# A change to a kernel

A Trainium2 kernel in Tile for eight cores. Each change is traced through the code before it is run; then its result is given, and at the end why.

## The inputs

From the reference program:

~~~python
kernel_name = 'mk_xattn_ffn_d1_seqx_r4_e438a9'
~~~

The reference program's inputs, by name, type and shape, before any split over the cores:

~~~text
x: bfloat16 [8, 512, 256]
ctx_1024: bfloat16 [8, 512, 256]
L0_xattn_Wq: bfloat16 [256, 256]
L0_xattn_bq: bfloat16 [256]
L0_xattn_Wk: bfloat16 [256, 256]
L0_xattn_bk: bfloat16 [256]
L0_xattn_Wv: bfloat16 [256, 256]
L0_xattn_bv: bfloat16 [256]
L0_xattn_gamma: bfloat16 [256]
L0_xattn_beta: bfloat16 [256]
L0_ffn_gate_w: bfloat16 [8, 256]
L0_ffn_expert_w: bfloat16 [8, 256, 256]
~~~

## The kernel

This version passes the check below.

~~~python
from concourse import bass, mybir
BF = mybir.dt.bfloat16
F32 = mybir.dt.float32
I32 = mybir.dt.int32
U32 = mybir.dt.uint32
ALU = mybir.AluOpType
AF = mybir.ActivationFunctionType
ET = mybir.EngineType
def input_shard_spec():
    sp = (("core_a", "core_b", "hbm"), None, None)
    return {"x": sp, "ctx_1024": sp}
def kernel(tc, ins, outs):
    nc = tc.nc
    with (
        tc.sbuf_pool(name="const", bufs=1) as cp,
        tc.sbuf_pool(name="work", bufs=2) as wp,
        tc.sbuf_pool(name="ptile", bufs=8) as pp,
        tc.psum_pool(name="psum", bufs=1) as sp,
        tc.manual_schedule(),
    ):
        _body(tc, nc, ins, outs[0], cp, wp, pp, sp)
def _body(tc, nc, ins, out, cp, wp, pp, sp):
    x, ctx = ins["x"], ins["ctx_1024"]
    x_sb = cp.tile([128, 4, 256], BF, name="x_sb")
    ctxT = cp.tile([128, 2, 512], BF, name="ctxT")
    wk = cp.tile([128, 2, 256], BF, name="wk")
    wq = cp.tile([128, 2, 256], BF, name="wq")
    wvT = cp.tile([128, 2, 256], BF, name="wvT")
    weT = cp.tile([128, 2, 2048], BF, name="weT")
    rows = cp.tile([1, 2, 16, 2, 16], BF, name="rows")
    bvb = cp.tile([128, 256], BF, name="bvb")
    wkD = cp.tile([128, 2, 16, 2, 16], BF, name="wkD")
    wqD = cp.tile([128, 2, 16, 2, 16], BF, name="wqD")
    gb = cp.tile([128, 2, 256], BF, name="gb")
    gw = cp.tile([8, 256], BF, name="gw")
    xr = x[0].rearrange("(c p) f -> p c f", p=128)
    nc.sync.dma_start(out=x_sb[:, 0, :], in_=xr[:, 0, :])
    nc.scalar.dma_start(out=wk[:], in_=ins["L0_xattn_Wk"][:, :].rearrange("(b p) i -> p b i", p=128))
    nc.sync.dma_start_transpose(out=ctxT[:], in_=ctx[0])
    nc.scalar.dma_start(out=wq[:], in_=ins["L0_xattn_Wq"][:, :].rearrange("(b p) i -> p b i", p=128))
    nc.scalar.dma_start(out=x_sb[:, 1, :], in_=xr[:, 1, :])
    nc.sync.dma_start_transpose(out=wvT[:], in_=ins["L0_xattn_Wv"][:, :])
    nc.sync.dma_start_transpose(out=weT[:], in_=ins["L0_ffn_expert_w"][:, :, :].rearrange("e f h -> (e f) h"))
    one1 = cp.tile([128, 128], BF, name="one1")
    onesm = cp.tile([128, 512], BF, name="onesm")
    ident = cp.tile([128, 128], BF, name="ident")
    negI = cp.tile([128, 128], BF, name="negI")
    iota8 = cp.tile([128, 8], F32, name="iota8")
    iotai = cp.tile([128, 8], I32, name="iotai")
    V = cp.tile([128, 4, 16, 32], BF, name="V")
    xb = cp.tile([128, 4, 256], BF, name="xb")
    st1 = cp.tile([128, 4, 6], F32, name="st1")
    mv1 = cp.tile([128, 4, 2], F32, name="mv1")
    rs1 = cp.tile([128, 4], F32, name="rs1")
    xn = cp.tile([128, 4, 256], BF, name="xn")
    KT = cp.tile([128, 4, 512], BF, name="KT")
    QT = cp.tile([128, 4, 512], BF, name="QT")
    xnT = cp.tile([128, 2, 512], BF, name="xnT")
    biasc = cp.tile([128, 8], F32, name="biasc")
    gT = cp.tile([128, 2, 8], BF, name="gT")
    warm = cp.tile([1, 1], F32, name="warm")
    mhalf = cp.tile([128, 4], F32, name="mhalf")
    chk = cp.tile([128, 4], F32, name="chk")
    okc = cp.tile([128, 4], F32, name="okc")
    o3 = cp.tile([128, 258], BF, name="o3")
    everys = [cp.tile([128, 8, 258 if c == 3 else 256], BF, name="ev%d" % c) for c in range(4)]
    ev3 = everys[3]
    okm = cp.tile([128, 1], BF, name="okm")
    flag = cp.tile([1, 1], I32, name="flag")
    nc.vector.memset(one1[:], 1.0)
    nc.vector.memset(onesm[:], 1.0)
    nc.vector.memset(mhalf[:], -0.5)
    nc.scalar.activation(out=warm[:], in_=one1[0:1, 0:1], func=AF.Exp)
    nc.gpsimd.dma_start(out=rows[:, 0], in_=ins["L0_xattn_bk"][:].rearrange("(h d) -> h d", d=16).unsqueeze(1).to_broadcast([16, 2, 16]).unsqueeze(0))
    nc.gpsimd.dma_start(out=rows[:, 1], in_=ins["L0_xattn_bq"][:].rearrange("(h d) -> h d", d=16).unsqueeze(1).to_broadcast([16, 2, 16]).unsqueeze(0))
    nc.gpsimd.affine_select(out=ident[:], in_=one1[:], compare_op=ALU.is_equal, fill=0.0, base=0, pattern=[[-1, 128]], channel_multiplier=1)
    nc.gpsimd.dma_start(out=x_sb[:, 2:4, :], in_=xr[:, 2:4, :])
    nc.gpsimd.dma_start(out=bvb[:], in_=ins["L0_xattn_bv"][:].unsqueeze(0).to_broadcast([128, 256]))
    nc.vector.memset(V[:].rearrange("p a b c -> p (a b c)").bitcast(U32), 0)
    def rstd(dst, var):
        nc.vector.tensor_scalar_add(dst, var, 1e-5)
        nc.gpsimd.tensor_tensor(out=dst, in0=dst, in1=mhalf[:, 0 : dst.shape[1]], op=ALU.pow)
    def ln1a(cs):
        for c in cs:
            nc.vector.bn_stats(st1[:, c, :], x_sb[:, c, :])
        for c in cs:
            nc.vector.bn_aggr(mv1[:, c, :], st1[:, c, :])
        lo, hi = cs[0], cs[-1] + 1
        rstd(rs1[:, lo:hi], mv1[:, lo:hi, 1])
    def ln1b(c):
        nc.vector.tensor_scalar(out=xn[:, c, :], in0=x_sb[:, c, :], scalar1=mv1[:, c, 0:1], scalar2=rs1[:, c : c + 1], op0=ALU.subtract, op1=ALU.mult)
    def wdup(ps, dst, src, h0, h1, eng):
        n = (h1 - h0) * 32
        b0 = h0 // 8
        for kb in range(2):
            nc.tensor.matmul(
                ps[:, kb * n : (kb + 1) * n],
                lhsT=src[:, b0, kb * 128 : (kb + 1) * 128],
                rhs=ident[:, 16 * (h0 - 8 * b0) : 16 * (h1 - 8 * b0)].rearrange("p (h d) -> p h d", d=16).unsqueeze(2).to_broadcast([128, h1 - h0, 2, 16]),
                start=True, stop=True, skip_group_check=True,
            )
        if eng is None:
            return
        sv = ps[:, 0 : 2 * n].rearrange("p (k m) -> p k m", k=2)
        dv = dst[:, :, h0:h1].rearrange("p k h j d -> p k (h j d)")
        if eng == "act":
            nc.scalar.activation(out=dv, in_=sv, func=AF.Copy)
        else:
            nc.vector.tensor_copy(dv, sv)
    def bank(i, shape=(128, 512), dt=F32):
        return sp.tile(list(shape), dt, name="b%d" % i, offset=2048 * i)
    def wdev(ps, dst, c):
        nc.vector.tensor_copy(dst[:, :, 4 * c : 4 * c + 4].rearrange("p k h j d -> p k (h j d)"), ps[:, 0:256].rearrange("p (k m) -> p k m", k=2))
    def dup(ap, c):
        return ap[:, 4 * c : 4 * c + 4].rearrange("p h j d -> p (h j d)")
    def dummy(k, n=512, ps=None):
        ps = ps or bank(6)
        for _ in range(k):
            nc.tensor.matmul(ps[:, 0:n], lhsT=onesm[:, 0:128], rhs=onesm[:, 0:n], start=True, stop=True, skip_group_check=True)
    def biases(bps):
        for i in range(2):
            for c in range(4):
                j = 4 * i + c
                nc.tensor.matmul(bps[:, j : j + 1], lhsT=dup(rows[:, i], c), rhs=onesm[0:1, 0:1], start=True, stop=True, skip_group_check=True)
        nc.vector.tensor_copy(biasc[:], bps[:, 0:8])
    def xtr(b, cs):
        n = len(cs) * 128
        ps = bank(b, [128, 2, 256], BF)
        for i, c in enumerate(cs):
            for kb in range(2):
                nc.tensor.transpose(ps[:, kb, i * 128 : (i + 1) * 128], xn[:, c, kb * 128 : (kb + 1) * 128], ident[:])
        nc.vector.tensor_copy(xnT[:, :, cs[0] * 128 : (cs[-1] + 1) * 128], ps[:, :, 0:n])
    pairs = [(0, (0, 1, 2, 3), qq) for qq in range(4)]
    pairs += [(c, (2 * kp, 2 * kp + 1), qh) for c in range(1, 4) for qh in range(2) for kp in range(2)]
    NP = len(pairs)
    def qk(t, S, hls):
        c, kcs, qq = t
        w = 512 // len(kcs)
        for kk, kc in enumerate(kcs):
            for hl in hls:
                o = (hl % 2) * 512 + kk * w
                dst = S[hl // 2][:, o : o + w]
                src = QT[32 * hl : 32 * hl + 32, c, :]
                if c:
                    dst = dst.rearrange("p (q r) -> p q r", r=32)
                    src = src.rearrange("p (r q) -> p q r", q=16)[:, 8 * qq : 8 * qq + 8, :]
                else:
                    src = src[:, qq * 128 : (qq + 1) * 128]
                nc.tensor.matmul(dst, lhsT=KT[32 * hl : 32 * hl + 32, c, kc * 128 : (kc + 1) * 128], rhs=src, start=True, stop=True, skip_group_check=True, tile_position=(32 * hl, 0))
    ring = [0]
    def stile(j=None):
        if j is None:
            j = ring[0] = (ring[0] + 1) % 3
        return sp.tile([128, 1024], F32, name="S%d" % j, offset=4096 * j)
    def ex(S):
        P = pp.tile([128, 1024], BF, name="P")
        nc.scalar.activation(out=P[:], in_=S[:], func=AF.Exp, scale=0.5, bias=-24.0)
        return P
    def pv(acc, P, t):
        c, kcs, qq = t
        w = 512 // len(kcs)
        for kk, kc in enumerate(kcs):
            for hl in range(4):
                o = (hl % 2) * 512 + kk * w
                nc.tensor.matmul(acc[32 * hl : 32 * hl + 32, qq * w : (qq + 1) * w], lhsT=V[:, kc, 4 * c + hl, :], rhs=P[hl // 2][:, o : o + w], start=kc == 0, stop=kc == 3, tile_position=(0, 32 * hl), skip_group_check=True)
    def state(c):
        d = dict(
            zt=wp.tile([128, 16, 32], F32, name="zt%d" % c),
            rec=wp.tile([128, 16], F32, name="rec%d" % c),
            y=wp.tile([128, 256], BF, name="y%d" % c),
            s1=wp.tile([128, 12], F32, name="s1%d" % c),
            m1=wp.tile([128, 2], F32, name="m1%d" % c),
            r1=wp.tile([128, 1], F32, name="r1%d" % c),
            t=wp.tile([128, 256], F32, name="t%d" % c),
            x2=wp.tile([128, 256], BF, name="x2%d" % c),
            s2=wp.tile([128, 6], F32, name="s2%d" % c),
            m2=wp.tile([128, 2], F32, name="m2%d" % c),
            r2=wp.tile([128, 1], F32, name="r2%d" % c),
            sc=wp.tile([128, 8], F32, name="sc%d" % c),
            mx=wp.tile([128, 8], F32, name="mx%d" % c),
            ix=wp.tile([128, 8], U32, name="ix%d" % c),
            oh=wp.tile([128, 8], F32 if c >= 2 else BF, name="oh%d" % c),
            xT=wp.tile([128, 2, 128], BF, name="xT%d" % c),
            o=wp.tile([128, 256], BF, name="o%d" % c),
            sm=wp.tile([128, 1], BF, name="sm%d" % c),
            nt=wp.tile([128, 256], BF, name="nt%d" % c),
            h=wp.tile([128, 256], BF, name="h%d" % c),
            xs=wp.tile([128, 256], F32, name="xs%d" % c),
            gj=wp.tile([128, 16], F32, name="gj%d" % c),
        )
        return d
    def z1(c, d, acc, h):
        zt, rec = d["zt"], d["rec"]
        q = slice(8 * h, 8 * h + 8)
        if c == 0:
            if h == 0:
                nc.vector.transpose(zt[:], acc[:].rearrange("p (r q) -> p q r", q=16))
        else:
            nc.vector.transpose(zt[:, q, :], acc[:, 256 * h : 256 * h + 256].rearrange("p (q r) -> p q r", r=32))
        nc.vector.reciprocal(rec[:, q], zt[:, q, 16])
    def z2(c, d, h, eng):
        zt, rec, y = d["zt"], d["rec"], d["y"]
        q = slice(8 * h, 8 * h + 8)
        f = slice(128 * h, 128 * h + 128)
        eng.tensor_tensor(out=zt[:, q, 0:16], in0=zt[:, q, 0:16], in1=rec[:, q].unsqueeze(2).to_broadcast([128, 8, 16]), op=ALU.mult)
        eng.tensor_tensor(out=y[:, f].rearrange("p (q d) -> p q d", d=16), in0=zt[:, q, 0:16], in1=xn[:, c, f].rearrange("p (q d) -> p q d", d=16), op=ALU.add)
    def z3(d, h):
        nc.vector.bn_stats(d["s1"][:, 6 * h : 6 * h + 6], d["y"][:, 128 * h : 128 * h + 128])
    def stat1(d):
        nc.vector.bn_aggr(d["m1"][:], d["s1"][:])
        rstd(d["r1"][:], d["m1"][:, 1:2])
    def guard(c, d):
        nc.vector.scalar_tensor_tensor(out=d["gj"][:], in0=d["zt"][:, :, 16], scalar=d["m1"][:, 1:2], in1=d["rec"][:], op0=ALU.add, op1=ALU.add, accum_out=chk[:, c : c + 1])
    def guard_row():
        nc.vector.tensor_scalar(out=okc[:], in0=chk[:], scalar1=1e30, scalar2=None, op0=ALU.is_le)
        with nc.allow_low_precision(reason="0 or 1"):
            nc.vector.tensor_reduce(out=o3[:, 256:258], in_=okc[:].unsqueeze(1).to_broadcast([128, 2, 4]), axis=mybir.AxisListType.X, op=ALU.min)
    def x2_pool(c, d):
        nc.vector.tensor_scalar(out=d["nt"][:], in0=d["y"][:], scalar1=d["m1"][:, 0:1], scalar2=d["r1"][:], op0=ALU.subtract, op1=ALU.mult)
        nc.gpsimd.tensor_tensor(out=d["t"][:], in0=d["nt"][:], in1=gb[:, 0, :], op=ALU.mult)
        nc.gpsimd.tensor_tensor(out=d["x2"][:], in0=d["t"][:], in1=xb[:, c, :], op=ALU.add)
    def x2_t(d):
        nc.vector.scalar_tensor_tensor(out=d["t"][:], in0=d["y"][:], scalar=d["m1"][:, 0:1], in1=gb[:, 0, :], op0=ALU.subtract, op1=ALU.mult)
    def x2_dve(c, d, acc_sum):
        with nc.allow_low_precision(reason="row sum feeds a bf16 matmul operand"):
            nc.vector.scalar_tensor_tensor(out=d["x2"][:], in0=d["t"][:], scalar=d["r1"][:], in1=xb[:, c, :], op0=ALU.mult, op1=ALU.add, accum_out=d["sm"][:] if acc_sum else None)
    def stat2(d):
        nc.vector.bn_stats(d["s2"][:], d["x2"][:])
        nc.vector.bn_aggr(d["m2"][:], d["s2"][:])
        rstd(d["r2"][:], d["m2"][:, 1:2])
    def hnorm(d):
        nc.vector.tensor_scalar(out=d["h"][:], in0=d["x2"][:], scalar1=d["m2"][:, 0:1], scalar2=d["r2"][:], op0=ALU.subtract, op1=ALU.mult)
        nc.gpsimd.tensor_tensor(out=d["xs"][:], in0=d["x2"][:], in1=d["h"][:], op=ALU.add)
    def htr(d, b=7):
        tp = bank(b, [128, 2, 128], BF)
        for kb in range(2):
            nc.tensor.transpose(tp[:, kb, :], d["h"][:, kb * 128 : (kb + 1) * 128], ident[:])
        nc.vector.tensor_copy(d["xT"][:], tp[:])
    def gate(d, gps):
        gate_mm(d, gps)
        gate_dve(d, gps)
    def gate_mm(d, gps):
        for kb in range(2):
            nc.tensor.matmul(gps, lhsT=d["xT"][:, kb, :], rhs=gT[:, kb, :], start=kb == 0, stop=kb == 1, skip_group_check=True)
    def gate_dve(d, gps):
        nc.vector.tensor_copy(d["sc"][:], gps)
        nc.vector.max(d["mx"][:], d["sc"][:])
        nc.vector.max_index(d["ix"][:], d["mx"][:], d["sc"][:])
        nc.vector.tensor_scalar(out=d["oh"][:], in0=iota8[:], scalar1=d["ix"][:, 0:1], scalar2=None, op0=ALU.is_equal)
    def ohb_mm(d, es):
        if 0 in es:
            d["ohb"] = bank(7, [128, 8, 128], BF)
            d["xm"] = wp.tile([128, 2, 8, 128], BF, name="xm")
        for e in es:
            nc.tensor.transpose(d["ohb"][:, e, :], d["oh"][:, e : e + 1].to_broadcast([128, 128]), ident[:])
    def ohb_tt(d, n):
        for kb in range(2):
            nc.vector.tensor_tensor(
                out=d["xm"][:, kb, 4 * n : 4 * n + 4, :],
                in0=d["ohb"][:, 4 * n : 4 * n + 4, :],
                in1=d["xT"][:, kb, :].unsqueeze(1).to_broadcast([128, 4, 128]),
                op=ALU.mult,
            )
    def experts_m(d, es, b=7):
        if 0 in es:
            d["sel"] = bank(b)[:, 0:256]
        for e in es:
            for kb in range(2):
                nc.tensor.matmul(d["sel"], lhsT=d["xm"][:, kb, e, :], rhs=weT[:, kb, e * 256 : (e + 1) * 256], start=e == 0 and kb == 0, stop=e == 7 and kb == 1, skip_group_check=True)
    def out_h(d):
        nc.vector.tensor_tensor(out=d["o"][:], in0=d["sel"], in1=d["xs"][:], op=ALU.add)
    def exp_mm(d, n, e_):
        for kb in range(2):
            nc.tensor.matmul(e_, lhsT=d["xT"][:, kb, :], rhs=weT[:, kb, n * 512 : (n + 1) * 512], start=kb == 0, stop=kb == 1, skip_group_check=True)
    def exp_sel(d, n, e_, eng):
        tmp = d["tmp%d" % n] = wp.tile([128, 2, 256], BF, name="tmp%d" % n)
        if eng == "act":
            for i in range(2):
                e = 2 * n + i
                nc.scalar.activation(out=tmp[:, i, :], in_=e_[:, i * 256 : (i + 1) * 256], func=AF.Copy, scale=d["oh"][:, e : e + 1])
        else:
            nc.vector.tensor_tensor(out=tmp[:], in0=e_.rearrange("p (e f) -> p e f", e=2), in1=d["oh"][:, 2 * n : 2 * n + 2].unsqueeze(2).to_broadcast([128, 2, 256]), op=ALU.mult)
    def exp_acc(d, n, sel, start, stop):
        for i in range(2):
            nc.tensor.matmul(sel, lhsT=ident[:], rhs=d["tmp%d" % n][:, i, :], start=start and i == 0, stop=stop and i == 1, skip_group_check=True)
    def send(c, o, eng):
        ev = everys[c]
        cc.remote_dma_broadcast_einops(ev[:], o[:], remote_sem=cc.sems[c], repeat="R p f -> S p R f")
        cc.wait_inc(cc.sems[c], 16, acquire=[ev[:]])
        eng.dma_start(out=out[:, c * 128 : (c + 1) * 128, :].rearrange("r p f -> p r f"), in_=ev[:, :, 0:256])
    def wd(ps, dst, src, c, eng="dve"):
        wdup(ps, dst, src, 4 * c, 4 * c + 4, eng)
    def mbank():
        return bank(7)
    def kmm(i, c, ps, o=0, n=512):
        w, src = ((wkD, ctxT), (wqD, xnT))[i]
        for kb in range(2):
            nc.tensor.matmul(ps[:, 0:n], lhsT=dup(w[:, kb], c), rhs=src[:, kb, o : o + n], start=kb == 0, stop=kb == 1, skip_group_check=True)
    def kev(i, c, ps, o=0, n=512, eng="dve"):
        dst = (KT, QT)[i][:, c, o : o + n]
        bias = biasc[:, 4 * i + c : 4 * i + c + 1]
        if eng == "act":
            nc.scalar.activation(out=dst, in_=ps[:, 0:n], func=AF.Identity, bias=bias, scale=1.0)
        else:
            nc.vector.tensor_scalar(out=dst, in0=ps[:, 0:n], scalar1=bias, scalar2=None, op0=ALU.add)
    def vmm(kc, ps):
        for kb in range(2):
            nc.tensor.matmul(ps, lhsT=ctxT[:, kb, kc * 128 : (kc + 1) * 128], rhs=wvT[:, kb, :], start=kb == 0, stop=kb == 1, skip_group_check=True)
    def vev(kc, ps):
        nc.vector.tensor_tensor(out=V[:, kc, :, 0:16], in0=ps.rearrange("p (h d) -> p h d", h=16), in1=bvb[:].rearrange("p (h d) -> p h d", h=16), op=ALU.add)
    dummy(4)
    ln1a([0])
    wps = bank(4)
    wd(wps, wkD, wk, 0, "act")
    dummy(2)
    ln1b(0)
    biases(bank(7))
    nc.vector.bn_stats(st1[:, 1, :], x_sb[:, 1, :])
    xtr(3, [0])
    wps = bank(5)
    wd(wps, wqD, wq, 0, "act")
    b0, b1, b2 = bank(0), bank(1), bank(2)
    kmm(0, 0, b0, 0, 256)
    kev(0, 0, b0, 0, 256, "act")
    nc.vector.bn_stats(st1[:, 2, :], x_sb[:, 2, :])
    nc.vector.bn_aggr(mv1[:, 1, :], st1[:, 1, :])
    rstd(rs1[:, 1:2], mv1[:, 1:2, 1])
    kmm(0, 0, b1, 256, 256)
    kmm(1, 0, b2, 0, 128)
    kev(1, 0, b2, 0, 128)
    kev(0, 0, b1, 256, 256, "act")
    ln1b(1)
    S = [stile(0), stile(1)]
    qk(pairs[0], S, (0, 1))
    qk(pairs[0], S, (2, 3))
    nc.gpsimd.dma_start(out=gb[:, 0, :], in_=ins["L0_xattn_gamma"][:].unsqueeze(0).to_broadcast([128, 256]))
    nc.vector.bn_stats(st1[:, 3, :], x_sb[:, 3, :])
    for c in (2, 3):
        nc.vector.bn_aggr(mv1[:, c, :], st1[:, c, :])
    xtr(4, [1])
    rstd(rs1[:, 2:4], mv1[:, 2:4, 1])
    b5 = bank(5)
    dummy(2, 512, b5)
    kmm(1, 0, b5, 128, 128)
    kev(1, 0, b5, 128, 128)
    nc.gpsimd.dma_start(out=gb[:, 1, :], in_=ins["L0_xattn_beta"][:].unsqueeze(0).to_broadcast([128, 256]))
    dummy(2, 512)
    ln1b(2)
    ln1b(3)
    nc.gpsimd.dma_start(out=gw[:], in_=ins["L0_ffn_gate_w"][:, :])
    nc.gpsimd.iota(iotai[:], [[1, 8]], base=0, channel_multiplier=0)
    cctx = tc.collective(replica_groups=[list(range(8))], shared_outs=[e[:] for e in everys], sems=4)
    cc = cctx.__enter__()
    T = {}
    D = {}
    accs = {}
    Ps = {}
    def do_pv(k):
        c = pairs[k][0]
        if c not in accs:
            accs[c] = bank(6)
        pv(accs[c], Ps[k], pairs[k])
    def slot(n):
        if n == 0:
            T["wk"] = bank(7)
            wd(T["wk"], wkD, wk, 1, None)
            T["wq"] = bank(4)
            wd(T["wq"], wqD, wq, 1, None)
        elif n == 1:
            xtr(6, [2, 3])
            wdev(T["wk"], wkD, 1)
            T["m"] = bank(5)
            kmm(1, 0, T["m"], 256, 256)
            kev(1, 0, T["m"], 256, 256)
        elif n == 2:
            wdev(T["wq"], wqD, 1)
            T["k"] = bank(6)
            kmm(0, 1, T["k"])
        elif n == 3:
            kev(0, 1, T["k"])
            T["q"] = bank(7)
            kmm(1, 1, T["q"])
        elif n == 4:
            kev(1, 1, T["q"])
            T["v0"] = bank(4)
            vmm(0, T["v0"][:, 0:256])
            vmm(1, T["v0"][:, 256:512])
        elif n == 5:
            vev(0, T["v0"][:, 0:256])
            vev(1, T["v0"][:, 256:512])
            T["v1"] = bank(7)
            vmm(2, T["v1"][:, 0:256])
            vmm(3, T["v1"][:, 256:512])
            nc.vector.memset(V[:, :, :, 16:17], 1.0)
        elif n == 6:
            vev(2, T["v1"][:, 0:256])
            vev(3, T["v1"][:, 256:512])
            for c in range(4):
                nc.gpsimd.tensor_tensor(out=xb[:, c, :], in0=x_sb[:, c, :], in1=gb[:, 1, :], op=ALU.add)
        elif n == 7:
            do_pv(0)
            T["m"] = bank(7)
            wd(T["m"], wkD, wk, 2)
            nc.vector.tensor_copy(iota8[:], iotai[:])
            nc.vector.tensor_scalar(out=negI[:], in0=ident[:], scalar1=-1.0 / 256.0, scalar2=None, op0=ALU.mult)
        elif n == 8:
            do_pv(1)
            do_pv(2)
            T["m"] = bank(7)
            wd(T["m"], wqD, wq, 2)
        elif n == 9:
            do_pv(3)
            T["m"] = bank(7)
            kmm(0, 2, T["m"])
            kev(0, 2, T["m"])
        elif n == 10:
            d = D[0] = state(0)
            z1(0, d, accs[0], 0)
            z1(0, d, accs[0], 1)
            T["m"] = bank(7)
            kmm(1, 2, T["m"])
            kev(1, 2, T["m"])
            z2(0, d, 0, nc.gpsimd)
            z2(0, d, 1, nc.gpsimd)
        elif n == 11:
            do_pv(4)
        elif n == 12:
            T["m"] = bank(7)
            wd(T["m"], wkD, wk, 3)
            do_pv(5)
            z3(D[0], 0)
            z3(D[0], 1)
            stat1(D[0])
        elif n == 13:
            D[1] = state(1)
            z1(1, D[1], accs[1], 0)
            T["m"] = bank(7)
            wd(T["m"], wqD, wq, 3)
            x2_pool(0, D[0])
            z2(1, D[1], 0, nc.gpsimd)
        elif n == 14:
            do_pv(6)
            T["m"] = bank(7)
            kmm(0, 3, T["m"])
            kev(0, 3, T["m"])
        elif n == 15:
            T["m"] = bank(7)
            kmm(1, 3, T["m"])
            kev(1, 3, T["m"])
            stat2(D[0])
            z3(D[1], 0)
        elif n == 16:
            do_pv(7)
            gps = bank(7)
            for b in range(2):
                nc.tensor.matmul(gps[:, b * 8 : b * 8 + 8], lhsT=gw[:, b * 128 : (b + 1) * 128], rhs=ident[0:8, 0:8], start=True, stop=True, skip_group_check=True)
            nc.vector.tensor_copy(gT[:], gps[:, 0:16].rearrange("p (b e) -> p b e", b=2))
            z1(1, D[1], accs[1], 1)
            hnorm(D[0])
            z2(1, D[1], 1, nc.gpsimd)
        elif n == 17:
            htr(D[0])
        elif n == 18:
            do_pv(8)
            gate(D[0], bank(7)[:, 0:8])
            z3(D[1], 1)
            stat1(D[1])
        elif n == 19:
            guard(0, D[0])
            x2_pool(1, D[1])
        elif n == 20:
            do_pv(9)
            ohb_mm(D[0], range(8))
            D[2] = state(2)
            z1(2, D[2], accs[2], 0)
            ohb_tt(D[0], 0)
            ohb_tt(D[0], 1)
            z2(2, D[2], 0, nc.gpsimd)
        elif n == 21:
            guard(1, D[1])
        elif n == 22:
            do_pv(10)
            stat2(D[1])
            experts_m(D[0], (0, 1))
        elif n == 23:
            experts_m(D[0], (2, 3))
            z3(D[2], 0)
        elif n == 24:
            do_pv(11)
            experts_m(D[0], (4, 5))
            hnorm(D[1])
        elif n == 25:
            experts_m(D[0], (6, 7))
            z1(2, D[2], accs[2], 1)
            z2(2, D[2], 1, nc.vector)
        elif n == 26:
            do_pv(12)
            out_h(D[0])
            send(0, D[0]["o"], nc.sync)
            z3(D[2], 1)
            stat1(D[2])
        elif n == 27:
            htr(D[1])
            x2_t(D[2])
        elif n == 28:
            do_pv(13)
            D[3] = state(3)
            z1(3, D[3], accs[3], 0)
            gate(D[1], bank(7)[:, 0:8])
            x2_dve(2, D[2], False)
            z2(3, D[3], 0, nc.gpsimd)
        elif n == 29:
            stat2(D[2])
            guard(2, D[2])
        elif n == 30:
            do_pv(14)
            ohb_mm(D[1], range(8))
            hnorm(D[2])
            ohb_tt(D[1], 0)
            ohb_tt(D[1], 1)
            z3(D[3], 0)
        elif n == 31:
            htr(D[2], 4)
    for k in range(NP):
        nS = None
        early_ = k < 3
        P0 = ex(S[0])
        if k + 1 < NP:
            if early_:
                nS = [stile(0), stile(1)]
            else:
                if k == 3:
                    ring[0] = 1
                nS = [stile(), stile()]
            qk(pairs[k + 1], nS, (0, 1) if early_ else (0, 1, 2, 3))
        slot(2 * k)
        P1 = ex(S[1])
        if early_:
            qk(pairs[k + 1], nS, (2, 3))
        Ps[k] = (P0, P1)
        S = nS
        slot(2 * k + 1)
    d2, d3 = D[2], D[3]
    do_pv(15)
    bank4 = bank(4)[:, 0:8]
    gate_mm(d2, bank4)
    z1(3, d3, accs[3], 1)
    z2(3, d3, 1, nc.vector)
    gate_dve(d2, bank4)
    z3(d3, 1)
    stat1(d3)
    x2_t(d3)
    guard(3, d3)
    guard_row()
    b2 = [bank(0), bank(1), bank(2), bank(3)]
    for n in range(4):
        exp_mm(d2, n, b2[n][:])
        exp_sel(d2, n, b2[n][:], "act")
    experts_m(D[1], range(4), 5)
    x2_dve(3, d3, True)
    sel2 = bank(4)
    m = mbank()
    for kb in range(2):
        sl = m[:, kb * 128 : (kb + 1) * 128]
        nc.tensor.matmul(sl, lhsT=d3["x2"][:, kb * 128 : (kb + 1) * 128], rhs=ident[:], start=True, stop=False, skip_group_check=True)
        nc.tensor.matmul(sl, lhsT=d3["sm"][:].to_broadcast([128, 128]), rhs=negI[:], start=False, stop=True, skip_group_check=True)
    nc.vector.tensor_copy(d3["xT"][:], m[:, 0:256].rearrange("p (k q) -> p k q", k=2))
    experts_m(D[1], range(4, 8), 5)
    gate(d3, bank(6)[:, 0:8])
    stat2(d3)
    out_h(D[1])
    send(1, D[1]["o"], nc.sync)
    for n in range(2):
        exp_acc(d2, n, sel2[:, 0:256], n == 0, n == 3)
    b3 = [bank(0), bank(1), bank(2), bank(3)]
    sel = bank(7)[:, 0:256]
    nc.tensor.matmul(sel, lhsT=ident[:], rhs=d3["x2"][:], start=True, stop=False, skip_group_check=True)
    exp_mm(d3, 0, b3[0][:])
    exp_mm(d3, 1, b3[1][:])
    for n in range(2, 4):
        exp_acc(d2, n, sel2[:, 0:256], n == 0, n == 3)
    d2["sel"] = sel2[:, 0:256]
    out_h(d2)
    send(2, d2["o"], nc.sync)
    exp_mm(d3, 2, b3[2][:])
    exp_mm(d3, 3, b3[3][:])
    for n in range(4):
        exp_sel(d3, n, b3[n][:], ("dve", "act")[n % 2])
    for n in range(4):
        exp_acc(d3, n, sel, False, n == 3)
    mr = wp.tile([128, 1], F32, name="mr")
    xq = wp.tile([128, 256], BF, name="xq")
    nc.vector.tensor_tensor(out=mr[:], in0=d3["m2"][:, 0:1], in1=d3["r2"][:], op=ALU.mult)
    nc.vector.tensor_scalar(out=xq[:], in0=d3["x2"][:], scalar1=mr[:], scalar2=None, op0=ALU.subtract)
    nc.vector.scalar_tensor_tensor(out=o3[:, 0:256], in0=sel, scalar=d3["r2"][:], in1=xq[:], op0=ALU.mult, op1=ALU.add)
    send(3, o3, nc.sync)
    cctx.__exit__(None, None, None)
    with nc.allow_low_precision(reason="0 or 1"):
        nc.vector.tensor_reduce(out=okm[:], in_=ev3[:, :, 256], axis=mybir.AxisListType.X, op=ALU.min)
    fps = bank(7)[0:1, 0:1]
    nc.tensor.matmul(fps, lhsT=okm[:], rhs=onesm[:, 0:1], start=True, stop=True, skip_group_check=True)
    nc.vector.tensor_scalar(out=flag[:], in0=fps, scalar1=127.5, scalar2=None, op0=ALU.is_lt)
    fv = nc.values_load(flag[:], min_val=0, max_val=1)
    QTf = QT[:].rearrange("p c q -> p (c q)")
    KTf = KT[:].rearrange("p c q -> p (c q)")
    xnf = xn[:].rearrange("p c f -> p (c f)")
    xbf = xb[:].rearrange("p c f -> p (c f)")
    def exact_chunk(c, V2, oall):
        Qc = wp.tile([128, 512], BF, name="e_q")
        Kc = wp.tile([128, 512], BF, name="e_k")
        Vc = wp.tile([128, 4, 128], BF, name="e_v")
        nc.gpsimd.tensor_copy(Qc[:], QTf[:, bass.ds(c * 512, 512)])
        nc.gpsimd.tensor_copy(Kc[:], KTf[:, bass.ds(c * 512, 512)])
        nc.gpsimd.tensor_copy(Vc[:], V2[:].rearrange("p k h d -> p k (h d)")[:, :, bass.ds(c * 128, 128)])
        acc = bank(6)
        for hl in range(4):
            g = slice(32 * hl, 32 * hl + 32)
            for qt in range(4):
                S = bank(qt % 2)
                nc.tensor.matmul(S[:], lhsT=Qc[g, qt * 128 : (qt + 1) * 128], rhs=Kc[g, :], start=True, stop=True, skip_group_check=True, tile_position=(32 * hl, 0))
                s_ok = wp.tile([128, 512], F32, name="e_ok")
                okn = wp.tile([128, 512], I32, name="e_okn")
                mxr = wp.tile([128, 1], F32, name="e_mx")
                P = wp.tile([128, 512], BF, name="e_p")
                PT = wp.tile([128, 4, 128], BF, name="e_pt")
                nc.gpsimd.memset(s_ok[:], float("-inf"))
                s_sb = wp.tile([128, 512], F32, name="e_s")
                nc.scalar.activation(out=s_sb[:], in_=S[:], func=AF.Copy)
                nc.vector.tensor_tensor(out=okn[:], in0=s_sb[:], in1=s_sb[:], op=ALU.is_equal)
                nc.vector.copy_predicated(s_ok[:], okn[:], s_sb[:])
                nc.vector.tensor_reduce(out=mxr[:], in_=s_ok[:], axis=mybir.AxisListType.X, op=ALU.max)
                nc.gpsimd.tensor_scalar(out=mxr[:], in0=mxr[:], scalar1=-0.5, scalar2=None, op0=ALU.mult)
                nc.scalar.activation(out=P[:], in_=s_ok[:], func=AF.Exp, bias=mxr[:], scale=0.5)
                tp = bank(2 + qt % 2, [128, 4, 128], BF)
                for kc in range(4):
                    nc.tensor.transpose(tp[:, kc, :], P[:, kc * 128 : (kc + 1) * 128], ident[:])
                nc.vector.tensor_copy(PT[:], tp[:])
                for kc in range(4):
                    nc.tensor.matmul(acc[g, qt * 128 : (qt + 1) * 128], lhsT=Vc[:, kc, g], rhs=PT[:, kc, :], start=kc == 0, stop=kc == 3, tile_position=(0, 32 * hl), skip_group_check=True)
        d = state(3)
        zt, rec, y = d["zt"], d["rec"], d["y"]
        za = wp.tile([128, 16, 16], F32, name="e_za")
        zb = wp.tile([128, 16, 16], F32, name="e_zb")
        zok = wp.tile([128, 16, 16], I32, name="e_zok")
        nc.vector.transpose(zt[:], acc[:].rearrange("p (r q) -> p q r", q=16))
        nc.vector.reciprocal(rec[:], zt[:, :, 16])
        nc.vector.tensor_tensor(out=za[:], in0=zt[:, :, 0:16], in1=rec[:].unsqueeze(2).to_broadcast([128, 16, 16]), op=ALU.mult)
        nc.vector.tensor_tensor(out=zok[:], in0=za[:], in1=za[:], op=ALU.is_equal)
        nc.gpsimd.memset(zb[:], 0.0)
        nc.vector.copy_predicated(zb[:], zok[:], za[:])
        nc.vector.tensor_tensor(out=y[:], in0=zb[:].rearrange("p q d -> p (q d)"), in1=xnf[:, bass.ds(c * 256, 256)], op=ALU.add)
        z3(d, 0)
        z3(d, 1)
        stat1(d)
        x2_t(d)
        nc.vector.scalar_tensor_tensor(out=d["x2"][:], in0=d["t"][:], scalar=d["r1"][:], in1=xbf[:, bass.ds(c * 256, 256)], op0=ALU.mult, op1=ALU.add)
        stat2(d)
        hnorm(d)
        htr(d)
        gate(d, bank(7)[:, 0:8])
        d["oh"] = wp.tile([128, 8], BF, name="e_oh")
        nc.vector.tensor_scalar(out=d["oh"][:], in0=iota8[:], scalar1=d["ix"][:, 0:1], scalar2=None, op0=ALU.is_equal)
        ohb_mm(d, range(8))
        ohb_tt(d, 0)
        ohb_tt(d, 1)
        experts_m(d, range(8))
        nc.vector.tensor_tensor(out=oall[:, bass.ds(c * 256, 256)], in0=d["sel"], in1=d["xs"][:], op=ALU.add)
    with tc.If(fv != 0, preferred_fallthrough_block=False):
        V2 = cp.tile([128, 4, 16, 32], BF, name="V2")
        vok = cp.tile([128, 4, 16, 32], mybir.dt.int16, name="vok")
        oall = cp.tile([128, 1024], BF, name="oall")
        eall = cp.tile([128, 8, 1024], BF, name="eall")
        nc.vector.tensor_tensor(out=vok[:], in0=V[:], in1=V[:], op=ALU.is_equal)
        nc.vector.memset(V2[:].rearrange("p a b c -> p (a b c)").bitcast(U32), 0)
        nc.vector.copy_predicated(V2[:], vok[:], V[:])
        with tc.For_i(0, 4, 1) as c:
            exact_chunk(c, V2, oall)
        with tc.collective(replica_groups=[list(range(8))], shared_outs=[eall[:]], sems=1) as cc:
            (recv,) = cc.sems
            cc.remote_dma_broadcast_einops(eall[:], oall[:], remote_sem=recv, repeat="R p f -> S p R f")
            cc.wait_inc(recv, 16, acquire=[eall[:]])
        for c in range(4):
            nc.sync.dma_start(out=out[:, c * 128 : (c + 1) * 128, :].rearrange("r p f -> p r f"), in_=eall[:, :, c * 256 : (c + 1) * 256])
~~~

## The check

Each version is built for the chip and then run in the instruction-level simulator with its race detector on. The run must end, and the outputs must be finite and agree with the reference within bounds. A version can fail by a data race, a semaphore race, a deadlock, NaN or inf, wrong values, a read of memory that it has not written, or a refusal by the build. The simulator fills memory that was never written with NaN and refuses most reads of bytes that still belong to an earlier tile. Tile gives a tile its slot at its first write; tiles of one tag take their slots in the order in which the code first writes them, while other ready work may be reordered; a deadlock over slots is found when the kernel is built. The race detector takes semaphore waits and drains, with what follows from them, as order. Queue order serves between TensorE's matmuls and transposes, except in the row-tile case below; on another engine it does not order a compute instruction's write after an earlier compute instruction's read, whatever the distance. It also counts as data races, when nothing orders them, two engines on one PSUM bank and 32-partition quadrant, reads included; two matmuls from different row tiles of one tiling mode into one bank and quadrant; and two Pool instructions in which different Q7 cores both read or both write the same 16 partitions, the cores being counted from each operand's start partition. A wait on an engine's compute instruction covers its earlier compute instructions. Most reads of SBUF or PSUM bytes last written under another tensor's name are refused, padding included.

## Change 1, to the kernel above

~~~diff
--- before.py
+++ after.py
@@ -224,6 +224,12 @@
     def x2_dve(c, d, acc_sum):
         with nc.allow_low_precision(reason="row sum feeds a bf16 matmul operand"):
             nc.vector.scalar_tensor_tensor(out=d["x2"][:], in0=d["t"][:], scalar=d["r1"][:], in1=xb[:, c, :], op0=ALU.mult, op1=ALU.add, accum_out=d["sm"][:] if acc_sum else None)
+    def stat2a(d):
+        nc.vector.bn_stats(d["s2"][:], d["x2"][:])
+    def stat2b(d):
+        nc.vector.bn_aggr(d["m2"][:], d["s2"][:])
+    def stat2c(d):
+        rstd(d["r2"][:], d["m2"][:, 1:2])
     def stat2(d):
         nc.vector.bn_stats(d["s2"][:], d["x2"][:])
         nc.vector.bn_aggr(d["m2"][:], d["s2"][:])
@@ -231,11 +237,13 @@
     def hnorm(d):
         nc.vector.tensor_scalar(out=d["h"][:], in0=d["x2"][:], scalar1=d["m2"][:, 0:1], scalar2=d["r2"][:], op0=ALU.subtract, op1=ALU.mult)
         nc.gpsimd.tensor_tensor(out=d["xs"][:], in0=d["x2"][:], in1=d["h"][:], op=ALU.add)
-    def htr(d, b=7):
+    def htr(d, b=7, ev=True):
         tp = bank(b, [128, 2, 128], BF)
         for kb in range(2):
             nc.tensor.transpose(tp[:, kb, :], d["h"][:, kb * 128 : (kb + 1) * 128], ident[:])
-        nc.vector.tensor_copy(d["xT"][:], tp[:])
+        d["tp"] = tp
+        if ev:
+            nc.vector.tensor_copy(d["xT"][:], tp[:])
     def gate(d, gps):
         gate_mm(d, gps)
         gate_dve(d, gps)
@@ -253,8 +261,8 @@
             d["xm"] = wp.tile([128, 2, 8, 128], BF, name="xm")
         for e in es:
             nc.tensor.transpose(d["ohb"][:, e, :], d["oh"][:, e : e + 1].to_broadcast([128, 128]), ident[:])
-    def ohb_tt(d, n):
-        for kb in range(2):
+    def ohb_tt(d, n, kbs=(0, 1)):
+        for kb in kbs:
             nc.vector.tensor_tensor(
                 out=d["xm"][:, kb, 4 * n : 4 * n + 4, :],
                 in0=d["ohb"][:, 4 * n : 4 * n + 4, :],
@@ -423,6 +431,10 @@
             z2(0, d, 0, nc.gpsimd)
             z2(0, d, 1, nc.gpsimd)
         elif n == 11:
+            gps = bank(7)
+            for b in range(2):
+                nc.tensor.matmul(gps[:, b * 8 : b * 8 + 8], lhsT=gw[:, b * 128 : (b + 1) * 128], rhs=ident[0:8, 0:8], start=True, stop=True, skip_group_check=True)
+            nc.vector.tensor_copy(gT[:], gps[:, 0:16].rearrange("p (b e) -> p b e", b=2))
             do_pv(4)
         elif n == 12:
             T["m"] = bank(7)
@@ -451,10 +463,7 @@
             z3(D[1], 0)
         elif n == 16:
             do_pv(7)
-            gps = bank(7)
-            for b in range(2):
-                nc.tensor.matmul(gps[:, b * 8 : b * 8 + 8], lhsT=gw[:, b * 128 : (b + 1) * 128], rhs=ident[0:8, 0:8], start=True, stop=True, skip_group_check=True)
-            nc.vector.tensor_copy(gT[:], gps[:, 0:16].rearrange("p (b e) -> p b e", b=2))
+            dummy(2, 512, bank(7))
             z1(1, D[1], accs[1], 1)
             hnorm(D[0])
             z2(1, D[1], 1, nc.gpsimd)
@@ -466,6 +475,7 @@
             z3(D[1], 1)
             stat1(D[1])
         elif n == 19:
+            dummy(1, 512, bank(7))
             guard(0, D[0])
             x2_pool(1, D[1])
         elif n == 20:
@@ -510,17 +520,18 @@
             x2_dve(2, D[2], False)
             z2(3, D[3], 0, nc.gpsimd)
         elif n == 29:
-            stat2(D[2])
-            guard(2, D[2])
+            ohb_mm(D[1], range(8))
+            stat2a(D[2])
+            ohb_tt(D[1], 0, (0,))
+            stat2b(D[2])
+            ohb_tt(D[1], 0, (1,))
+            stat2c(D[2])
         elif n == 30:
             do_pv(14)
-            ohb_mm(D[1], range(8))
-            hnorm(D[2])
-            ohb_tt(D[1], 0)
             ohb_tt(D[1], 1)
             z3(D[3], 0)
         elif n == 31:
-            htr(D[2], 4)
+            hnorm(D[2])
     for k in range(NP):
         nS = None
         early_ = k < 3
@@ -542,22 +553,26 @@
         slot(2 * k + 1)
     d2, d3 = D[2], D[3]
     do_pv(15)
+    z1(3, d3, accs[3], 1)
+    htr(d2, 4, False)
+    experts_m(D[1], range(8), 5)
+    z2(3, d3, 1, nc.vector)
+    z3(d3, 1)
+    stat1(d3)
+    nc.vector.tensor_copy(d2["xT"][:], d2["tp"][:])
+    x2_t(d3)
+    b2 = [bank(0), bank(1), bank(2), bank(3)]
     bank4 = bank(4)[:, 0:8]
     gate_mm(d2, bank4)
-    z1(3, d3, accs[3], 1)
-    z2(3, d3, 1, nc.vector)
+    x2_dve(3, d3, True)
     gate_dve(d2, bank4)
-    z3(d3, 1)
-    stat1(d3)
-    x2_t(d3)
     guard(3, d3)
-    guard_row()
-    b2 = [bank(0), bank(1), bank(2), bank(3)]
+    out_h(D[1])
+    send(1, D[1]["o"], nc.sync)
     for n in range(4):
         exp_mm(d2, n, b2[n][:])
         exp_sel(d2, n, b2[n][:], "act")
-    experts_m(D[1], range(4), 5)
-    x2_dve(3, d3, True)
+    guard_row()
     sel2 = bank(4)
     m = mbank()
     for kb in range(2):
@@ -565,11 +580,8 @@
         nc.tensor.matmul(sl, lhsT=d3["x2"][:, kb * 128 : (kb + 1) * 128], rhs=ident[:], start=True, stop=False, skip_group_check=True)
         nc.tensor.matmul(sl, lhsT=d3["sm"][:].to_broadcast([128, 128]), rhs=negI[:], start=False, stop=True, skip_group_check=True)
     nc.vector.tensor_copy(d3["xT"][:], m[:, 0:256].rearrange("p (k q) -> p k q", k=2))
-    experts_m(D[1], range(4, 8), 5)
     gate(d3, bank(6)[:, 0:8])
     stat2(d3)
-    out_h(D[1])
-    send(1, D[1]["o"], nc.sync)
     for n in range(2):
         exp_acc(d2, n, sel2[:, 0:256], n == 0, n == 3)
     b3 = [bank(0), bank(1), bank(2), bank(3)]
~~~

### Trace

1. The diff, hunk by hunk, in order.
   - `stat2a`, `stat2b`, `stat2c`: `stat2` split in three; tiles `s2`, `m2`, `r2`.
   - `htr(d, b=7, ev=True)`: keeps `d["tp"]`, makes the copy to `xT` optional; a PSUM bank as BF `[128, 2, 128]`.
   - `ohb_tt(d, n, kbs=(0, 1))`: the half of `xm` is selectable.
   - Slot 11: the `gT` matmuls and copy arrive, bank 7.
   - Slot 16: the `gT` block leaves; `dummy(2, 512, bank(7))` arrives.
   - Slot 19: `dummy(1, 512, bank(7))` arrives.
   - Slots 29 to 31: `ohb_mm(D[1])` and half of `ohb_tt` move to 29; `stat2(D[2])` becomes three calls; `guard(2, D[2])` leaves 29; `hnorm(D[2])` moves to 31; `htr(D[2], 4)` leaves 31.
   - Tail: `z1(3)` first, `htr(d2, 4, False)`, `experts_m(D[1], range(8), 5)`, a later copy of `tp`, `x2_dve` earlier, `out_h`/`send(1)` earlier, `guard_row` after the `exp_sel` loop.
   - Tail, second hunk: the second half of `experts_m` and the old `out_h`/`send(1)` leave.

2. Split statistics. Slot 29 runs `stat2a`, `stat2b`, `stat2c` on `D[2]`: `bn_stats` writes `s2`, `bn_aggr` reads `s2` and writes `m2`, `rstd` reads `m2` and writes `r2`. `x2_dve(2, D[2], False)` in slot 28 wrote `x2`. Reader `hnorm(D[2])` is now in slot 31. Every operand has its writer earlier under the same tile.

3. Slot 11, `gT`. Does `gw` exist by then, and is bank 7 free? `gw` is loaded before the collective opens, `ident` is long written. Slot 10's bank 7 holds `kmm(1, 2)`, read by `kev(1, 2)` on the Vector engine; the new `bank(7)` tile is ordered after that reader by its release. Slot 12 takes bank 7 for `wd(..., 3)` after the `tensor_copy(gT...)` reads it. The first reader of `gT` is slot 18's `gate`. Closed by those lines.

4. The dummies. Slot 16: bank 7 was last read by `kev(1, 3)` in slot 15; slot 17's `htr(D[0])` takes the bank next, from the same TensorE queue. Slot 19: bank 7 was last read by `gate_dve`'s `tensor_copy(d["sc"][:], gps)` in slot 18; slot 20's `ohb_mm(D[0])` follows. A dummy's output has no reader, and `dummy(4)` at the start has the same shape of use: operands `onesm[:, 0:128]` and `onesm[:, 0:512]`, 512 fp32 columns, exactly one 2 KiB bank. Legal.

5. Slots 29 and 30, bank 7. `gate(D[1], bank(7)[:, 0:8])` in slot 28 finishes with `oh` written. `ohb_mm(D[1], range(8))` takes bank 7 as `[128, 8, 128]` BF, 2048 bytes. Slot 29 reads `ohb[:, 0:4]` for kb 0 and 1, slot 30 reads `ohb[:, 4:8]` for both. No bank 7 tile is taken between them; the next is `mbank()` in the tail. Is `xm` complete? Parts (n=0, kb=0), (n=0, kb=1), (n=1, both): all four quarters. `htr(D[1])` in slot 27 copied `xT`. Complete.

6. Bank 4 in the tail. The ring: at k=3 `ring[0] = 1`, so the next pair uses S2, S0; then S1, S2; then S0, S1; period three. k=14 is the eleventh step after 3, remainder 2, so the last pair uses S0 and S1, banks 0 to 3. S2 (banks 4, 5) was last read by an `ex` of pair 14, which is tracked. `htr(d2, 4, False)` writes bank 4 and `experts_m(D[1], range(8), 5)` writes bank 5 as a single open group there, start at e=0, kb=0 and stop at e=7. `d2["tp"]` is copied to `xT` before `bank4 = bank(4)[:, 0:8]` is taken, so the old tile is not read after its successor. `gate_mm(d2, bank4)` follows the copy, and `exp_mm(d2, ...)` too. `hnorm(D[2])` in slot 31 wrote `h` before the transposes. `sel2 = bank(4)` comes after `gate_dve` read the scores. No conflict.

7. Chunk 3 order. `z1(3, ..., 1)` follows `do_pv(15)`; then `z2`, `z3(d3, 1)`, `stat1(d3)`, `x2_t(d3)`, `x2_dve(3, d3, True)`. `t` and `r1` are written before `x2_dve` reads them, and `sm` before the matmul with `negI`. `accs[3]` in bank 6 is last read by `z1`, before `gate(d3, bank(6)[:, 0:8])`. `out_h(D[1])` reads `sel` in bank 5 after all eight experts, and `xs` from slot 24. Sends stay in the order 0, 1, 2, 3. This stands.

8. The removed `guard(2, D[2])`: where is it restored? `guard` writes `accum_out=chk[:, c : c + 1]`, one fp32 column per chunk. The remaining calls are `guard(0, D[0])` in slot 19, `guard(1, D[1])` in slot 21 and `guard(3, d3)` in the tail. The tail hunk shows `guard(3, d3)` and `guard_row()`, no call with 2. The second `guard(` removal has no matching addition. Columns 0, 1, 3 of `chk` are written; column 2 is not. No memset of `chk` is printed: the memsets cover `one1`, `onesm`, `mhalf`, `V`.

9. Who reads column 2? `guard_row` runs `nc.vector.tensor_scalar(out=okc[:], in0=chk[:], scalar1=1e30, ..., op0=ALU.is_le)` over all four columns. `chk` belongs to the `const` pool with `bufs=1` and its own name, so nothing else writes those bytes under that name. The 128 words of column 2 are never written: NaN fill in the simulator, read by a Vector instruction on every schedule.

10. Would the value only steer the fallback? If NaN passed silently, the comparison would probably give 0, the flag would be 1 and the exact branch would recompute the output, so finite right values are conceivable. The read itself is still of memory never written, which the check counts as a failure, and it comes before any output comparison.

11. Weighing. The moved work on banks 4, 5 and 7 has writers and readers in order, and no operand breaks a rule. The one certain fault is the lost `guard(2, D[2])`: `guard_row` reads `chk[:, 2:3]` unwritten. The forecast is a refused uninitialised read at `okc`; a less likely form is NaN reported on the way.

Verdict before the run: it reads memory that it has not written, or goes out of bounds (chance of passing: 4 in 100).

### Result

The version read memory that it had not written, or went out of bounds.

~~~text
concourse.bass_interp.WorkerFailure: Worker process crashed during simulation: 2 (exit code 1), 5 (exit code 1), 7 (exit code 1), 8 (exit code 1)
Worker 2 raised RuntimeError: Attempt to read data for sbuf tensor chk_146 (id: 37) accessed memory that's partially uninitialized
(The other workers' errors are in this exception's `raised`, and on stderr.)
~~~

## Trying a fix

Step 8 found this fault: `guard(2, D[2])` left slot 29 and was added nowhere. The partly uninitialized tensor `chk_146` is the tile `chk`; column 2 is missing, and `guard_row` reads all four. The repair restores that call after `stat2c(D[2])`, leaving the reordering intact.

~~~diff
--- before.py
+++ after.py
@@ -527,4 +527,5 @@
             ohb_tt(D[1], 0, (1,))
             stat2c(D[2])
+            guard(2, D[2])
         elif n == 30:
             do_pv(14)
~~~

With the call back, columns 0 to 3 of `chk` each have a writer before `guard_row`. Its inputs `zt`, `rec` and `m1` of chunk 2 are complete by slot 26, and `gj` is allocated in `state(2)`, so no space is added. The remaining risk is a fault behind this read in the moved tail work on banks 4 and 5, but writers and readers there appear ordered, as do the dummies on bank 7. Chance of passing: 93 in 100.

The patched version passed the check.

The run confirms the patch for this check; the patched version was not run on a chip. It cures the fault: column 2 of `chk` has its writer again before `guard_row()`. It adds one Vector instruction to slot 29, where the kernel before change 1 had it; the rest of change 1 stays. By the code, the tail beside `guard(3, d3)` would also do, since `zt`, `rec` and `m1` of chunk 2 still stand there.

## Why change 1 failed

The deciding rule is the check's: a Vector instruction's read of bytes never written is refused. In the kernel before the change, the same `guard_row` was protected by the call in slot 29, because `guard` is the only printed writer of `chk` and fills one column per call.

A chip would be harmed too, by the code. Column 2 would hold leftover bytes. A value above 1e30, or a NaN if the comparison gives 0 for it, would send the run needlessly into the `tc.If` branch; a small leftover would let chunk 2's overflow pass unguarded, so the fallback could be skipped when needed. Not run.

The trace in hindsight. Steps 8 and 9 decided it, by listing every remaining `guard` call and then the four-column read in `guard_row`.

Step 8 has two false phrases. Its list of memsets leaves out those of `V2`, `s_ok` and `zb` in the fallback; none of them touches `chk`. The other is "The second `guard(` removal has no matching addition". The diff removes exactly one `guard(` call, `guard(2, D[2])`; `guard(3, d3)` is an unchanged context line. The cause depends on neither.

Step 10 was right that the read itself would be refused; what value the comparison gives for NaN stays untested. The bank order traced in steps 3 to 7 holds, and the patched version keeps those lines.

To carry over. When a rescheduling moves calls that each fill one column of a shared tile, count the calls per column before the instruction that reads the whole tile.
